# A change to a kernel

A Trainium2 kernel in raw Bass. Each change is traced through the code before it is run; then its result is given, and at the end why.

## The inputs

The reference program's inputs, by name, type and shape:

~~~text
L0_attn_a_x: float32 [8, 512, 128]
L0_attn_a_qkv_w: float32 [384, 128]
L0_attn_a_qkv_b: float32 [384]
L0_attn_a_proj_w: float32 [128, 128]
L0_attn_a_proj_b: float32 [128]
L0_attn_b_Wq: float32 [16, 128, 64]
L0_attn_b_Wk: float32 [16, 128, 64]
L0_attn_b_Wv: float32 [16, 128, 64]
L0_attn_b_Wo: float32 [16, 64, 128]
L0_attn_b_bq: float32 [16, 64]
L0_attn_b_bk: float32 [16, 64]
L0_attn_b_bv: float32 [16, 64]
L0_attn_b_bo: float32 [128]
L0_ffn_ln_gamma: float32 [128]
L0_ffn_ln_beta: float32 [128]
L0_ffn_fc1_q: int32 [128, 512]
L0_ffn_fc1_scales: float32 [1, 512]
L0_ffn_fc1_bias: float32 [512]
L0_ffn_fc2_q: int32 [512, 128]
L0_ffn_fc2_scales: float32 [4, 128]
L0_ffn_fc2_bias: float32 [128]
~~~

## The kernel

This version passes the check below. Parts that the changes do not touch are left out, as marked.

~~~python
from contextlib import ExitStack
import numpy as np
import concourse.bass as bass
from concourse import mybir
F32 = mybir.dt.float32
F32R = mybir.dt.float32r
BF16 = mybir.dt.bfloat16
I32 = mybir.dt.int32
ALU = mybir.AluOpType
ACT = mybir.ActivationFunctionType
AX = mybir.AxisListType
P = 128
D = 128
B, N = 8, 512
TT = N // P
BANK = 512
EPS = 1e-5
HA, DA = 16, 8
GH = 4
NG = HA // GH
HB, DB = 16, 64
NP = HB // 2
FF = 512
# ... lines 24 to 29 left out
def wait(eng, sem, v):
    if fits(v):
        eng.wait_ge(sem, v)
def waits(eng, met, *pairs):
    for _, n in pairs:
        if not isinstance(n, int):
            eng.compute_val(n)
    eng.wait_ge(*met)
    for sem, n in pairs:
        wait(eng, sem, n)
def mean_and_variance(nc, dve, stats_done, n, x_of_tile, stats, mv, consts):
    for t in range(TT):
        last = nc.vector.bn_stats(stats[:, t, :], x_of_tile(t))
# ... lines 43 to 45 left out
        last = nc.vector.bn_aggr(mv[:, t, :], stats[:, t, :])
# ... lines 47 to 53 left out
        last = nc.vector.tensor_scalar(out[:, t, :], x_of_tile(t), mv[:, t, 0:1], rstd[:, t:t + 1],
                                       ALU.subtract, ALU.mult)
    return last
def phase_a_inputs(nc, X, IDENT, d, scratch):
    q_d, k_d, v_d = scratch
    with ExitStack() as ctx:
        sb = lambda n, s, t: ctx.enter_context(nc.sbuf_tensor(n, s, t))
        ps = lambda n, s, t: ctx.enter_context(nc.psum_tensor(n, s, t))
        sem = lambda n: ctx.enter_context(nc.semaphore(n))
        W = sb("wa_raw", [P, 5, P], F32)
        WH = sb("wa_hi", [P, 4, P], F32R)
        WL = sb("wa_lo", [P, 4, P], F32R)
        BQK = sb("qk_bias", [P, 4], F32)
        BV = sb("v_bias", [P, P], F32)
# ... lines 68 to 74 left out
        XT = sb("xt", [P, N], F32)
        XTH = sb("xt_hi", [P, N], F32R)
        XTL = sb("xt_lo", [P, N], F32R)
# ... lines 78 to 83 left out
        pT = ps("p_xt", [P, N], F32)
        pQ = ps("p_qk", [P, 4, N], F32)
        pV = ps("p_v", [P, TT, P], F32)
        w_in = sem("a0_w_in")
        x_in = sem("a0_x_in")
        w_split = sem("a0_w_split")
# ... lines 90 to 206 left out
        def _(dve):
# ... lines 208 to 214 left out
            def stage_rest(c, ahead):
# ... lines 216 to 223 left out
                for g in range(NG):
                    src = pV[:, :, g * 32:(g + 1) * 32].rearrange("p t (h d) -> p t h d", h=GH)
                    bias = BV[:, g * 32:(g + 1) * 32].rearrange("p (h d) -> p h d", h=GH)
# ... lines 227 to 248 left out
def phase_a_attention(nc, IDENT, d, scratch, o_d):
    q_d, k_d, v_d = scratch
    SLOTS = B * NG
    with ExitStack() as ctx:
        sb = lambda n, s, t: ctx.enter_context(nc.sbuf_tensor(n, s, t))
        ps = lambda n, s, t: ctx.enter_context(nc.psum_tensor(n, s, t))
        sem = lambda n: ctx.enter_context(nc.semaphore(n))
# ... lines 256 to 260 left out
        NM = [sb(f"neg_max{r}", [P, TT, GH], F32) for r in range(2)]
        NMF = sb("neg_max_rows", [GH, N], F32)
        ZERO = sb("zero", [GH, N], F32)
        NMH = sb("neg_max_hi", [GH, N], F32R)
        NML = sb("neg_max_lo", [GH, N], F32R)
        OT = sb("o_t", [P, N], F32)
        SEL = sb("select_rows", [P, 36], F32)
        RD = sb("recip_den", [P, 4, GH], F32)
        OX = [sb(f"o_rows{r}", [32, GH, 16, DA], F32) for r in range(2)]
        pM = ps("p_max", [P, 2, N], F32)
        pS = [ps(f"p_scores{u}", [P, 2, N], F32) for u in range(2)]
        pO = ps("p_out", [P, N], F32)
        pX = ps("p_misc", [P, N], F32)
        stacks_set = sem("a_stacks_set")
# ... lines 275 to 277 left out
        sm_reduced = sem("a_sm_reduced")
        nm_turned = sem("a_nm_turned")
        nm_copied = sem("a_nm_copied")
        nm_split = sem("a_nm_split")
        st_filled = sem("a_st_filled")
        exp_done = sem("a_exp")
        pv_done = sem("a_pv")
# ... lines 285 to 301 left out
        def _(sp):
            sp.wait_ge(stacks_set, 5)
            def load(b, g):
                wait(sp, pv_done, (b * NG + g - NG) * TT + TT)
                sp.dma_start(Q[g][0:32].bitcast(F32), q_d[b, g * GH:(g + 1) * GH].rearrange("h r n -> r h n"))\
                    .then_inc(loaded[g], 16)
                sp.dma_start(K[g][0:32].bitcast(F32), k_d[b, g * GH:(g + 1) * GH].rearrange("h r n -> r h n"))\
                    .then_inc(loaded[g], 16)
                sp.dma_start(V[g][:], v_d[b, :, g]).then_inc(loaded[g], 16)
            def rows(b, g):
# ... lines 312 to 337 left out
        def _(pool):
            def split(b, g):
                n = b * NG + g
                pool.wait_ge(nm_copied, n + 1)
                pb, pg = batch_of(b, g, -1)
                wait(pool, rows_in[pg], (pb + 1) * 32)
                nc.gpsimd.tensor_tensor(NMH[:], NMF[:], ZERO[:], ALU.add).then_inc(nm_split, 1)
                pool.wait_ge(nm_split, n * 2 + 1)
                nc.gpsimd.tensor_tensor(NML[:], NMF[:], NMH[:].bitcast(F32), ALU.subtract).then_inc(nm_split, 1)
# ... lines 347 to 354 left out
        def _(pe):
            def smax_unit(b, g, h, qt):
                n = (b * NG + g) * 16 + h * TT + qt
                if h == 0 and qt == 0:
                    pe.wait_ge(loaded[g], (b + 1) * 48)
                wait(pe, sm_reduced, n - 1)
                nc.tensor.matmul(pM[:, qt % 2, :], Q[g][0:32, h, qt * P:(qt + 1) * P], K[g][0:32, h, :],
                                 start=True, stop=True).then_inc(sm_filled, 1)
# ... lines 363 to 371 left out
            def pv(b, g, kt):
                s = b * NG + g
                pe.wait_ge(exp_done, s * 8 + kt * 2 + 2)
                if kt == 0:
                    wait(pe, ot_copied, s)
                for h in range(GH):
                    last = nc.tensor.matmul(pO[32 * h:32 * h + 32, :], V[g][:, kt, h, :], PR[kt][:, h, :],
                                            start=(kt == 0), stop=(kt == TT - 1), skip_group_check=True)
                last.then_inc(pv_done, 1)
            def turn_max(b, g):
                s = b * NG + g
                pe.wait_ge(sm_reduced, s * 16 + 16)
                wait(pe, o_done, s - 2)
                for qt in range(TT):
                    last = nc.tensor.transpose(pX[0:GH, qt * P:(qt + 1) * P], NM[g % 2][:, qt, :], IDENT[:])
                last.then_inc(nm_turned, 1)
# ... lines 388 to 400 left out
            def body(b, first, last):
                for g in range(NG):
# ... lines 403 to 405 left out
                    ahead = not (last and g >= NG - 2)
# ... lines 407 to 454 left out
            def body(b, first, last):
                for g in range(NG):
                    for kt in range(TT):
                        exp_unit(b, g, kt, 0)
                        if kt == 0 and not (first and g == 0):
                            copy_out(*batch_of(b, g, -1))
                        exp_unit(b, g, kt, 1)
                        if kt == 0 and not (last and g == NG - 1):
                            copy_max(*batch_of(b, g, 1))
# ... lines 464 to 467 left out
        def _(dve):
            def reduce_unit(b, g, h, qt):
# ... lines 470 to 473 left out
                nc.vector.tensor_reduce(NM[g % 2][:, qt, h:h + 1], pM[:, qt % 2, :], AX.X, ALU.max,
                                        negate=True).then_inc(sm_reduced, 1)
            def finish(b, g):
# ... lines 477 to 479 left out
                nc.vector.reciprocal(RD[:], o[:, :, 32:36]).then_inc(o_recip, 1)
# ... lines 481 to 483 left out
                for m in range(4):
                    part = slice(32 * m, 32 * m + 32)
                    dst = OX[g % 2][:, :, m:16:4, :].rearrange("r h k d -> r k h d")
# ... lines 487 to 489 left out
            def body(b, first, last):
                for g in range(NG):
                    ahead = not (last and g >= NG - 2)
                    for h in range(GH):
                        if ahead:
                            for qt in range(TT):
                                reduce_unit(*batch_of(b, g, 2), h, qt)
                        if h == 1 and not (first and g == 0):
                            finish(*batch_of(b, g, -1))
# ... lines 499 to 501 left out
            last.then_inc(stacks_set, 1)
            dve.wait_ge(stacks_set, 1)
            for g in range(NG):
                nc.vector.memset(K[g][32:34].bitcast(F32), 1.0).then_inc(stacks_set, 1)
# ... lines 506 to 511 left out
def phase_ffn(nc, X, IDENT, d, name, attn=None, tail=None, out=None):
    with ExitStack() as ctx:
        sb = lambda n, s, t: ctx.enter_context(nc.sbuf_tensor(f"{name}_{n}", s, t))
        ps = lambda n, s, t: ctx.enter_context(nc.psum_tensor(f"{name}_{n}", s, t))
        sem = lambda n: ctx.enter_context(nc.semaphore(f"{name}_{n}"))
        Q1 = sb("fc1_q", [P, FF], I32)
# ... lines 518 to 539 left out
        pT = ps("p_t", [P, N], F32)
        pF = ps("p_f", [P, 2, N], F32)
        pZ = ps("p_z", [P, TT, P], F32)
        w_in = sem("w_in")
        w_deq = sem("w_deq")
        w_split = sem("w_split")
# ... lines 546 to 577 left out
        if tail is not None:
# ... lines 579 to 583 left out
            BV = sb("v_b", [P, NP], F32)
# ... lines 585 to 592 left out
            XTH = sb("xt_hi", [P, N], F32R)
            XTL = sb("xt_lo", [P, N], F32R)
# ... lines 595 to 617 left out
        def tiles(c):
# ... lines 619 to 627 left out
        def _(sp):
            sp.dma_start(Q1[:], d["fc1_q"]).then_inc(w_in, 16)
            sp.dma_start(S1[:], d["fc1_s"].partition_broadcast(P)).then_inc(w_in, 16)
            sp.dma_start(Q2[:], d["fc2_q"].rearrange("(f p) n -> p f n", p=P)).then_inc(w_in, 16)
            sp.dma_start(S2[:], d["fc2_s"].partition_broadcast(P)).then_inc(w_in, 16)
            sp.dma_start(GB[:], d["gb"]).then_inc(w_in, 16)
            sp.dma_start(B1[:], d["b1"]).then_inc(w_in, 16)
            sp.dma_start(B2[:], d["b2"].partition_broadcast(P)).then_inc(w_in, 16)
            if attn is not None:
                sp.dma_start(WP[:], d["wp"]).then_inc(w_in, 16)
                sp.dma_start(PB[:], d["bp"].partition_broadcast(P)).then_inc(w_in, 16)
            if tail is not None:
                sp.dma_start(WV[:], d["wv2"]).then_inc(w_in, 16)
                sp.dma_start(WO[:], d["wo"].rearrange("(p r) n -> r p n", r=P)).then_inc(w_in, 16)
                sp.dma_start(BV[:], d["bv2"]).then_inc(w_in, 16)
                sp.dma_start(BO[:], d["bo"].partition_broadcast(P)).then_inc(w_in, 16)
# ... lines 644 to 649 left out
            def keep(c):
                if tail is not None:
                    waits(sp, (w_in, 16 * W_LOADS), (xt_hi, c + 1))
                    sp.dma_start(XTH_all[:, bass.ds(c * N, N)].bitcast(F32), XTH[:].bitcast(F32)).then_inc(xt_kept, 16)
                    waits(sp, (w_in, 16 * W_LOADS), (xt_lo, c + 1))
                    sp.dma_start(XTL_all[:, bass.ds(c * N, N)].bitcast(F32), XTL[:].bitcast(F32)).then_inc(xt_kept, 16)
# ... lines 656 to 660 left out
            def body(c, ahead, behind):
                if ahead:
                    load_o(c + 1)
                if behind:
                    keep(c - 1)
# ... lines 666 to 669 left out
            if out is not None:
                with sp.Fori(0, B) as c:
                    sp.wait_ge(x_new, c + 1)
                    sp.dma_start(out[c].rearrange("(t p) d -> p t d", p=P), X[:, tiles(c), :]).then_inc(stored, 16)
                sp.wait_ge(stored, 16 * B)
        @block.gpsimd
        def _(pool):
            def bias_x(c):
                nc.gpsimd.tensor_tensor(X[:, tiles(c), :], X[:, tiles(c), :],
                                        PB[:].unsqueeze(1).broadcast_to([P, TT, P]), ALU.add).then_inc(biased, 1)
            def roots(c):
                def step(k, ins):
                    ins.then_inc(ln_root, 1)
                    waits(pool, (pool_set, 1), (ln_root, c * 5 + k))
                waits(pool, (pool_set, 1), (ln_mv, c + 1), (xn_ready, c))
# ... lines 685 to 692 left out
            def residual(c):
# ... lines 694 to 696 left out
                waits(pool, (pool_set, 1), (xs_ready, c + 1), (x_new, c))
                nc.gpsimd.tensor_tensor(XR[:], XS[:], X[:, tiles(c), :], ALU.add).then_inc(xr_ready, 1)
            def first(c):
# ... lines 700 to 703 left out
            def root3(c):
                waits(pool, (pool_set, 1), (ln3_mv, c + 1))
                nc.gpsimd.tensor_scalar(ve3[:], mv3[:, :, 1], EPS, None, ALU.add).then_inc(ln3_root, 1)
                pool.wait_ge(ln3_root, c + 1)
                nc.gpsimd.tensor_tensor(rstd3[:], ve3[:], minus_half[:], ALU.pow).then_inc(ln3_rstd, 1)
            def bias_out(c):
                waits(pool, (pool_set, 1), (xn3_ready, c + 1))
# ... lines 711 to 713 left out
            def body(c, ahead, behind):
                if ahead:
                    if attn is not None:
                        bias_x(c + 1)
                    roots(c + 1)
                if tail is not None:
                    root3(c)
                if ahead:
                    residual(c + 1)
                if tail is not None:
                    bias_out(c)
            nc.gpsimd.memset(minus_half[:], -0.5).then_inc(pool_set, 1)
            pool.wait_ge(pool_set, 1)
            pool.wait_ge(w_in, 16 * W_LOADS)
# ... lines 728 to 732 left out
        def _(act):
            def copy_ot(c):
                act.wait_ge(ot_turned, c + 1)
                wait(act, proj_done, c)
                nc.scalar.activation(OT[:], pT[:], ACT.Copy).then_inc(ot_copied, 1)
# ... lines 738 to 749 left out
            def turn_hi(c):
# ... lines 751 to 753 left out
                nc.scalar.activation(XTH[:], pT3[:], ACT.Copy).then_inc(xt_hi, 1)
            def v_left(c, t):
# ... lines 756 to 758 left out
                nc.scalar.activation(V[:, t, 0:N], pV[:, 0, :], ACT.Copy).then_inc(v_act, 1)
            def first(c):
# ... lines 761 to 763 left out
            def body(c, ahead, behind):
                if behind and tail is not None:
                    turn_hi(c - 1)
                silu(c, 0)
                silu(c, 1)
                if ahead and attn is not None:
                    copy_ot(c + 1)
                silu(c, 2)
                silu(c, 3)
                if behind and tail is not None:
                    for t in range(TT):
                        v_left(c - 1, t)
                if ahead:
                    copy_ht(c + 1)
# ... lines 778 to 782 left out
            act.wait_ge(w_in, 16 * W_LOADS)
            over_batches(act, first, None, body, behind)
        @block.tensor
        def _(pe):
# ... lines 787 to 792 left out
            def project(c):
                pe.wait_ge(ot_copied, c + 1)
                wait(pe, x_mid, c)
                for t in range(TT):
                    last = nc.tensor.matmul(pP[:, t, :], OT[:, t * P:(t + 1) * P], WP[:], start=True, stop=True)
                last.then_inc(proj_done, 1)
# ... lines 799 to 830 left out
            def values(c, t):
# ... lines 832 to 834 left out
                xt = slice(t * P, (t + 1) * P)
                for half in range(2):
                    w = slice(half * N, (half + 1) * N)
                    wait(pe, (v_act, v_dve)[half], c * TT + t)
# ... lines 839 to 842 left out
            def first(c):
# ... lines 844 to 847 left out
            def body(c, ahead, behind):
                if behind and tail is not None:
                    turn_xt(c - 1)
                fc1(c, 0)
                fc1(c, 1)
                if ahead and attn is not None:
                    turn_ot(c + 1)
                fc1(c, 2)
                fc1(c, 3)
                if ahead and attn is not None:
                    project(c + 1)
                if behind and tail is not None:
                    values(c - 1, 0)
                    values(c - 1, 1)
                fc2(c)
                if behind and tail is not None:
                    values(c - 1, 2)
                    values(c - 1, 3)
                if ahead:
                    turn_h(c + 1)
# ... lines 868 to 872 left out
            pe.wait_ge(w_split, 2 if tail is None else 4)
            pe.wait_ge(w_in, 16 * W_LOADS)
# ... lines 875 to 880 left out
            over_batches(pe, first, None, body, behind)
        @block.vector
        def _(dve):
            def x_middle(c):
                dve.wait_ge(proj_done, c + 1)
                dve.wait_ge(biased, c + 1)
                nc.vector.tensor_tensor(X[:, tiles(c), :], pP[:], X[:, tiles(c), :], ALU.add).then_inc(x_mid, 1)
            def tile_of(c):
                return lambda t: X[:, c * TT + t, :]
            def ln(c):
                if attn is not None:
                    x_middle(c)
                    waits(dve, (w_in, 16 * W_LOADS), (x_mid, c + 1), (ln_rstd, c * 2))
                else:
                    waits(dve, (w_in, 16 * W_LOADS), (ln_rstd, c * 2))
                mean_and_variance(nc, dve, ln_stats, c, tile_of(c), stats, mv, (w_in, 16 * W_LOADS)).then_inc(ln_mv, 1)
# ... lines 897 to 902 left out
            def split_h(c):
# ... lines 904 to 907 left out
                nc.vector.tensor_tensor(HTL[:], HT[:], HTH[:].bitcast(F32), ALU.subtract).then_inc(ht_lo, 1)
            def x_final(c):
                dve.wait_ge(fc2_done, c + 1)
                dve.wait_ge(xr_ready, c + 1)
                nc.vector.scalar_tensor_tensor(X[:, tiles(c), :], pZ[:], 0.5, XR[:], ALU.mult, ALU.add)\
                    .then_inc(x_new, 1)
            def ln3(c):
                waits(dve, (w_in, 16 * W_LOADS), (x_new, c + 1), (ln3_rstd, c))
                mean_and_variance(nc, dve, ln3_stats, c, tile_of(c), stats3, mv3, (w_in, 16 * W_LOADS)).then_inc(ln3_mv, 1)
# ... lines 917 to 920 left out
            def turn_lo(c):
# ... lines 922 to 924 left out
                nc.vector.tensor_tensor(XTL[:], pT3[:], XTH[:].bitcast(F32), ALU.subtract).then_inc(xt_lo, 1)
# ... lines 926 to 930 left out
            def first(c):
# ... lines 932 to 934 left out
            def body(c, ahead, behind):
                if behind and tail is not None:
                    turn_lo(c - 1)
                if ahead:
                    ln(c + 1)
                if behind and tail is not None:
                    v_right(c - 1, 0)
                    v_right(c - 1, 1)
                if ahead:
                    norms(c + 1)
                x_final(c)
                if tail is not None:
                    ln3(c)
                if behind and tail is not None:
                    v_right(c - 1, 2)
                    v_right(c - 1, 3)
                if tail is not None:
                    norm3(c)
                if ahead:
                    split_h(c + 1)
# ... lines 955 to 959 left out
            dve.wait_ge(w_in, 16 * W_LOADS)
            nc.vector.scalar_tensor_tensor(W1[:], Q1[:], -128.0, S1[:], ALU.add, ALU.mult).then_inc(w_deq, 1)
            nc.vector.scalar_tensor_tensor(W2[:], Q2[:], -128.0, S2[:], ALU.add, ALU.mult).then_inc(w_deq, 1)
            nc.vector.tensor_scalar(B2[:], B2[:], 0.5, None, ALU.mult).then_inc(w_deq, 3)
            dve.wait_ge(w_deq, 5)
            nc.vector.tensor_copy(W1H[:], W1[:]).then_inc(w_split, 1)
            dve.wait_ge(w_split, 1)
            nc.vector.tensor_tensor(W1L[:], W1[:], W1H[:].bitcast(F32), ALU.subtract).then_inc(w_split, 1)
            if tail is not None:
                nc.vector.tensor_copy(WVH[:], WV[:]).then_inc(w_split, 1)
                dve.wait_ge(w_split, 3)
                nc.vector.tensor_tensor(WVL[:], WV[:], WVH[:].bitcast(F32), ALU.subtract).then_inc(w_split, 1)
                for j in range(NP):
                    last = nc.vector.tensor_copy(BVB[:, j, :], BV[:, j:j + 1].broadcast_to([P, P]))
                last.then_inc(bias_wide, 1)
                dve.wait_ge(bias_sum, 1)
                nc.vector.tensor_tensor(BOV[:], pV[:, 0, 0:P], BO[:], ALU.add).then_inc(bias_total, 1)
            over_batches(dve, first, None, body, behind)
def phase_b_attention(nc, X, IDENT, d, XTH, XTL, v_d):
    with ExitStack() as ctx:
        sb = lambda n, s, t: ctx.enter_context(nc.sbuf_tensor(f"b_{n}", s, t))
        ps = lambda n, s, t: ctx.enter_context(nc.psum_tensor(f"b_{n}", s, t))
        sem = lambda n: ctx.enter_context(nc.semaphore(f"b_{n}"))
        K2R = 96
        R = range(2)
        WQK = [sb(f"w{r}", [P, 2, P], F32) for r in R]
        WH = [sb(f"w_hi{r}", [P, 2, P], F32R) for r in R]
        WL = [sb(f"w_lo{r}", [P, 2, P], F32R) for r in R]
        V = [sb(f"v{r}", [P, TT, P], F32) for r in R]
        Q1 = [sb(f"q1_{r}", [P, 2, N], F32R) for r in R]
        K1 = [sb(f"k1_{r}", [P, 2, N], F32R) for r in R]
        Q2 = [sb(f"q2_{r}", [K2R, 2, N], F32R) for r in R]
        K2 = [sb(f"k2_{r}", [K2R, 2, N], F32R) for r in R]
# ... lines 993 to 999 stand in the diff
        MK = sb("mask_k", [P, 3 * P], BF16)
        PA = [sb(f"probs_a{h}", [P, 2, N], F32) for h in R]
        PB = [sb(f"probs_b{h}", [P, N], F32) for h in R]
        DS = [sb(f"den_sum{h}", [P, N - P], F32) for h in R]
# ... lines 1004 to 1016 stand in the diff
        w_in = [sem(f"w_in{r}") for r in R]
        v_in = [sem(f"v_in{r}") for r in R]
        w_split = sem("w_split")
        q_mm = sem("q_mm")
        k_mm = sem("k_mm")
        hi_done = sem("hi")
        lo_done = sem("lo")
        copied = [sem(f"copied{r}") for r in R]
        sm_filled = sem("sm_filled")
        sm_reduced = sem("sm_reduced")
        nm_turned = sem("nm_turned")
        nm_split = sem("nm_split")
        rows_in = [sem(f"rows_in{r}") for r in R]
        st_filled = sem("st_filled")
        exp_done = sem("exp")
# ... lines 1032 to 1037 stand in the diff
        x_added = sem("x_added")
# ... lines 1039 to 1051 stand in the diff
            return (m, 0) if r == 1 else (m - 1, 1)
        def batch(m):
            return m // HALF
        def pair(m, r):
            return (m % HALF) * 2 + r
        def span(start, n):
            return slice(start, start + n) if isinstance(start, int) else bass.ds(start, n)
        @block.sync
        def _(sp):
# ... lines 1061 to 1098 stand in the diff
            def split(m, r):
                i = 2 * m + r
                pool.wait_ge(w_in[r], (m + 1) * 16)
                wait(pool, k_mm, i - 1)
                nc.gpsimd.tensor_tensor(WH[r][:], WQK[r][:], ZERO[:], ALU.add).then_inc(w_split, 1)
# ... lines 1104 to 1115 stand in the diff
                    for k in range(2):
# ... lines 1117 to 1139 stand in the diff
        @block.tensor
        def _(pe):
# ... lines 1142 to 1173 stand in the diff
                bank = pM[:, qt % 2, :]
                nc.tensor.matmul(bank[:, 0:n], Q1[r][:, h, qt * P:(qt + 1) * P], K1[r][:, h, 0:n],
                                 start=True, stop=False)
                nc.tensor.matmul(bank[:, qt * P:(qt + 1) * P], EYE[:], MQ[:], start=False, stop=True)\
                    .then_inc(sm_filled, 1)
# ... lines 1179 to 1185 stand in the diff
                    n = N - q0
                    bank = pA[:, kt * N:kt * N + n] if part == 0 else pB[:, (kt - 2) * 256:(kt - 2) * 256 + n]
                    keys = slice(kt * P, (kt + 1) * P)
                    nc.tensor.matmul(bank, K1[r][:, h, keys], Q1[r][:, h, q0:N], start=True, stop=False)
                    nc.tensor.matmul(bank, K2[r][:, h, keys], Q2[r][:, h, q0:N], start=False, stop=False)
                    if kt < 3:
                        last = nc.tensor.matmul(bank[:, 0:P], EYE[:], MK[:, P:2 * P], start=False, stop=True)
                    else:
                        last = nc.tensor.matmul(bank, EYE[:], MK[:, 0:2 * P], start=False, stop=True)
                last.then_inc(st_filled, 1)
            def pv(m, r, kt):
                i = 2 * m + r
                pe.wait_ge(exp_done, i * 4 + (3 if kt < 2 else 4))
                if kt == 0:
                    pe.wait_ge(v_in[r], (m + 1) * 16)
                    wait(pe, z_done, i)
                for h in R:
                    probs = PA[h][:, kt, 0:N - kt * P] if kt < 2 else \
                        PB[h][:, (kt - 2) * 256 + (kt - 2) * P:(kt - 1) * 256]
                    last = nc.tensor.matmul(pZ[h * DB:(h + 1) * DB, kt * P:N], V[r][:, kt, h * DB:(h + 1) * DB],
                                            probs, start=(kt == 0), stop=(kt == TT - 1), skip_group_check=True)
# ... lines 1207 to 1253 stand in the diff
            for h in R:
# ... lines 1255 to 1272 stand in the diff
                i = 2 * m + r
# ... lines 1274 to 1305 stand in the diff
                                                   hi[r][0:DB, h, :].bitcast(F32), ALU.add, ALU.subtract)\
                        .then_inc(lo_done, 1)
            def reduce_unit(m, r, h, qt):
                i = 2 * m + r
                dve.wait_ge(sm_filled, i * 8 + h * 4 + qt + 1)
                if h == 0 and qt == 0:
                    wait(dve, nm_turned, i - 1)
                nc.vector.tensor_reduce(NM[r][:, qt, h:h + 1], pM[:, qt % 2, 0:(qt + 1) * P], AX.X, ALU.max,
                                        negate=True).then_inc(sm_reduced, 1)
            def split_max(m, r):
                i = 2 * m + r
                dve.wait_ge(nm_turned, i + 1)
                if r == 0:
# ... lines 1319 to 1333 stand in the diff
            def add_out(m, r):
# ... lines 1335 to 1356 stand in the diff
            last_set.then_inc(stacks_set, 1)
            dve.wait_ge(stacks_set, 1)
            for r in R:
                last_set = nc.vector.memset(K2[r][DB:DB + 2].bitcast(F32), 1.0)
            last_set.then_inc(stacks_set, 1)
            dve.wait_ge(const_in, 48)
            low(0, 0, 0)
            low(0, 0, 1)
            for h in R:
                for qt in range(TT):
                    reduce_unit(0, 0, h, qt)
            split_max(0, 0)
            over_slots(dve, body)
            normalize_z(B * HALF - 1, 1)
            add_out(B * HALF - 1, 1)
def program(nc, d, out):
    q_d = nc.dram_tensor("q_stacks", (B, HA, 4 * DA, N), F32).ap()
    k_d = nc.dram_tensor("k_stacks", (B, HA, 4 * DA, N), F32).ap()
    va_d = nc.dram_tensor("v_first", (B, P, NG, TT, GH, 32), F32).ap()
    vb_d = nc.dram_tensor("v_second", (B, NP, P, TT, P), F32).ap()
    o_d = nc.dram_tensor("o_first", (HA, B, 32, P), F32).ap()
    with nc.sbuf_tensor("x", [P, B * TT, P], F32) as X, nc.sbuf_tensor("ident", [P, P], F32) as IDENT:
        phase_a_inputs(nc, X, IDENT, d, (q_d, k_d, va_d))
        phase_a_attention(nc, IDENT, d, (q_d, k_d, va_d), o_d)
        with nc.sbuf_tensor("xt_all_hi", [P, B * N], F32R) as XTH, nc.sbuf_tensor("xt_all_lo", [P, B * N], F32R) as XTL:
            phase_ffn(nc, X, IDENT, d, "f1", attn=o_d, tail=(XTH, XTL, vb_d))
            phase_b_attention(nc, X, IDENT, d, XTH, XTL, vb_d)
        phase_ffn(nc, X, IDENT, d, "f2", out=out)
def lay_out(i):
    wq, wk, wv = np.split(i["L0_attn_a_qkv_w"], 3, axis=0)
    bq, bk, bv = np.split(i["L0_attn_a_qkv_b"], 3)
    half = np.arange(D).reshape(HA, DA)
    half = np.roll(half, DA // 2, axis=1).reshape(D)
# ... lines 1390 to 1399 left out
    return {
        "x": c(i["L0_attn_a_x"]),
        "wa": c(np.stack([wq.T, wq[half].T, wk.T, wk[half].T, wv.T], 1)),
        "bqk": c(np.stack([bq, bq[half], bk, bk[half]], 1)),
# ... lines 1404 to 1416 left out
        "wqk2": c(np.stack([i["L0_attn_b_Wq"].transpose(1, 0, 2).reshape(D, NP, P),
                            i["L0_attn_b_Wk"].transpose(1, 0, 2).reshape(D, NP, P)], 2)),
        "wv2": c(i["L0_attn_b_Wv"].transpose(1, 0, 2).reshape(D, HB * DB)),
        "wo": c(i["L0_attn_b_Wo"].reshape(HB * DB, D)),
# ... lines 1421 to 1436 left out
~~~

## The check

Each version is built for the chip and then run in the instruction-level simulator with its race detector on. The run must end, and the outputs must be finite and agree with the reference within bounds. A version can fail by a data race, a semaphore race, a deadlock, NaN or inf, wrong values, a read of memory that it has not written, or a refusal by the build. The simulator fills memory that was never written with NaN and refuses most reads of bytes that still belong to an earlier tile.

## Change 1, to the kernel above

~~~diff
--- before.py
+++ after.py
@@ -993,7 +993,8 @@
         BQ = sb("bq", [DB, HB], F32)
         BK = sb("bk", [DB, HB], F32)
         WO = sb("wo", [P, NP, P], F32)
-        ONES = sb("ones", [P, DB], F32)
+        GATHER = sb("gather_den", [P, 2, 32], F32)
+        SPREAD = sb("spread_den", [P, TT, P], F32)
         ZERO = sb("zero", [P, 2, P], F32)
         EYE = sb("eye", [P, P], BF16)
         MQ = sb("mask_q", [P, P], BF16)
@@ -1004,13 +1005,15 @@
         NM = [sb(f"neg_max{r}", [P, TT, 2], F32) for r in R]
         NMH = sb("neg_max_hi", [2, N], F32R)
         NML = sb("neg_max_lo", [2, N], F32R)
-        RD = sb("recip_den", [P, N], F32)
+        RDC = sb("recip_den", [P, P], F32)
+        RD = sb("recip_den_rows", [P, N], F32)
         Z = [sb(f"z{r}", [P, N], F32) for r in R]
         pM = ps("p_max", [P, 2, N], F32)
         pA = ps("p_scores_a", [P, 2 * N], F32)
         pB = ps("p_scores_b", [P, N], F32)
         pZ = ps("p_z", [P, N], F32)
-        pU = [ps(f"p_misc{u}", [P, N], F32) for u in R]
+        pO = ps("p_out", [P, N], F32)
+        pT = ps("p_max_rows", [2, N], F32)
         const_in = sem("const_in")
         masks_set = sem("masks_set")
         stacks_set = sem("stacks_set")
@@ -1032,6 +1035,8 @@
         den_step = sem("den_step")
         pv_done = sem("pv")
         den_done = sem("den")
+        den_spread = sem("den_spread")
+        rd_copied = sem("recip_copied")
         recip_done = sem("recip")
         z_done = sem("z")
         wo_done = sem("wo_mm")
@@ -1039,13 +1044,13 @@
         block = ctx.enter_context(nc.Block())
         HALF = NP // 2
         def over_slots(eng, body):
-            body(0, 0, True, False)
-            body(0, 1, False, False)
+            body(0, 0, True, False, True)
+            body(0, 1, False, False, True)
             with eng.Fori(1, B * HALF - 1) as m:
-                body(m, 0, False, False)
-                body(m, 1, False, False)
-            body(B * HALF - 1, 0, False, False)
-            body(B * HALF - 1, 1, False, True)
+                body(m, 0, False, False, True)
+                body(m, 1, False, False, True)
+            body(B * HALF - 1, 0, False, False, False)
+            body(B * HALF - 1, 1, False, True, False)
         def next_of(m, r):
             return (m, 1) if r == 0 else (m + 1, 0)
         def before(m, r):
@@ -1061,38 +1066,40 @@
             sp.dma_start(BQ[:], d["bq2"]).then_inc(const_in, 16)
             sp.dma_start(BK[:], d["bk2"]).then_inc(const_in, 16)
             sp.dma_start(WO[:], d["wo"].rearrange("(j r) n -> r j n", r=P)).then_inc(const_in, 16)
-            def load(m, r):
-                i = 2 * m + r
+            def load_w(m, r):
+                now = pair(m, r) if isinstance(m, int) else sp.snap(pair(m, r))
+                waits(sp, (stacks_set, 2), (w_split, 2 * (2 * m + r) - 2))
+                sp.dma_start(WQK[r][:], d["wqk2"][:, now]).then_inc(w_in[r], 16)
+            def load_v(m, r):
                 now = pair(m, r) if isinstance(m, int) else sp.snap(pair(m, r))
                 rows_of = batch(m) if isinstance(m, int) else sp.snap(batch(m))
-                waits(sp, (stacks_set, 2), (w_split, 2 * i - 2))
-                sp.dma_start(WQK[r][:], d["wqk2"][:, now]).then_inc(w_in[r], 16)
-                waits(sp, (stacks_set, 2), (pv_done, 4 * i - 4))
+                waits(sp, (stacks_set, 2), (pv_done, 4 * (2 * m + r) - 4))
                 sp.dma_start(V[r][:], v_d[rows_of, now]).then_inc(v_in[r], 16)
             def copy_high(m, r):
-                i = 2 * m + r
-                sp.wait_ge(hi_done, 4 * i + 2)
+                sp.wait_ge(hi_done, 6 * (2 * m + r) + 2)
                 sp.dma_start(Q2[r][0:DB].bitcast(F32), Q1[r][0:DB].bitcast(F32)).then_inc(copied[r], 16)
-                sp.wait_ge(hi_done, 4 * i + 4)
-                sp.dma_start(K1[r][DB:2 * DB].bitcast(F32), K1[r][0:DB].bitcast(F32)).then_inc(copied[r], 16)
             def rows(m, r):
                 i = 2 * m + r
                 sp.wait_ge(nm_split, 2 * i + 1)
                 sp.dma_start(Q2[r][DB:DB + 1].bitcast(F32), NMH[:].bitcast(F32)).then_inc(rows_in[r], 16)
                 sp.wait_ge(nm_split, 2 * i + 2)
                 sp.dma_start(Q2[r][DB + 1:DB + 2].bitcast(F32), NML[:].bitcast(F32)).then_inc(rows_in[r], 16)
-            def body(m, r, first, last):
+            def body(m, r, first, last, ahead):
+                n = next_of(m, r)
+                if ahead:
+                    load_w(m + 1, r)
                 if not last:
-                    n = next_of(m, r)
-                    copy_high(*n)
-                    if not (isinstance(m, int) and m == B * HALF - 1):
-                        load(m + 1, r)
+                    load_v(*n)
                     rows(*n)
+                if ahead:
+                    copy_high(m + 1, r)
             sp.wait_ge(stacks_set, 2)
             for r in R:
-                load(0, r)
+                load_w(0, r)
+            load_v(0, 0)
             copy_high(0, 0)
             rows(0, 0)
+            copy_high(0, 1)
             over_slots(sp, body)
         @block.gpsimd
         def _(pool):
@@ -1104,12 +1111,14 @@
                 pool.wait_ge(w_split, 2 * i + 1)
                 nc.gpsimd.tensor_tensor(WL[r][:], WQK[r][:], WH[r][:].bitcast(F32), ALU.subtract)\
                     .then_inc(w_split, 1)
-            def body(m, r, first, last):
-                i = 2 * m + r
+            def body(m, r, first, last, ahead):
+                i = 2 * m + r
+                if ahead:
+                    split(m + 1, r)
                 for h in R:
                     n = i * 6 + h * 3
                     pool.wait_ge(exp_done, i * 4 + h * 2 + 1)
-                    wait(pool, den_done, i * 2 + h - 1)
+                    wait(pool, den_done, i)
                     nc.gpsimd.tensor_tensor(DS[h][:], PA[h][:, 0, P:N], PA[h][:, 1, 0:N - P], ALU.add)\
                         .then_inc(den_step, 1)
                     pool.wait_ge(exp_done, i * 4 + h * 2 + 2)
@@ -1117,23 +1126,26 @@
                         pool.wait_ge(den_step, n + k + 1)
                         nc.gpsimd.tensor_tensor(DS[h][:, P:N - P], DS[h][:, P:N - P],
                                                 PB[h][:, k * 256:k * 256 + 256], ALU.add).then_inc(den_step, 1)
-                if not last:
-                    if r == 0:
-                        split(m + 1, 0) if not (isinstance(m, int) and m == B * HALF - 1) else None
-                    else:
-                        split(m + 1, 1)
             nc.gpsimd.memset(MQ[:], MASKED).then_inc(masks_set, 1)
             nc.gpsimd.memset(MK[:, 0:2 * P], MASKED).then_inc(masks_set, 1)
-            nc.gpsimd.memset(ONES[:], 1.0).then_inc(masks_set, 1)
+            nc.gpsimd.memset(SPREAD[:], 1.0).then_inc(masks_set, 1)
+            nc.gpsimd.memset(GATHER[:], 0.0).then_inc(masks_set, 1)
             nc.gpsimd.memset(EYE[:], 1.0).then_inc(masks_set, 1)
             nc.gpsimd.memset(ZERO[:], 0.0).then_inc(masks_set, 1)
-            pool.wait_ge(masks_set, 5)
+            pool.wait_ge(masks_set, 6)
             nc.gpsimd.affine_select(out=MQ[:], in_=MQ[:], compare_op=ALU.is_gt, fill=0.0, base=0,
                                     pattern=[[1, P]], channel_multiplier=-1).then_inc(masks_set, 1)
             nc.gpsimd.affine_select(out=MK[:, P:2 * P], in_=MK[:, P:2 * P], compare_op=ALU.is_gt, fill=0.0,
                                     base=0, pattern=[[-1, P]], channel_multiplier=1).then_inc(masks_set, 1)
             nc.gpsimd.affine_select(out=EYE[:], in_=EYE[:], compare_op=ALU.is_equal, fill=0.0, base=0,
                                     pattern=[[-1, P]], channel_multiplier=1).then_inc(masks_set, 1)
+            nc.gpsimd.affine_select(out=SPREAD[:].rearrange("p t (h c) -> p t h c", h=2),
+                                    in_=SPREAD[:].rearrange("p t (h c) -> p t h c", h=2),
+                                    compare_op=ALU.is_equal, fill=0.0, base=0,
+                                    pattern=[[-32, TT], [-16, 2], [0, DB]], channel_multiplier=1)\
+                .then_inc(masks_set, 1)
+            nc.gpsimd.memset(GATHER[:, 0, 0:16], 1.0).then_inc(masks_set, 1)
+            nc.gpsimd.memset(GATHER[:, 1, 16:32], 1.0).then_inc(masks_set, 1)
             for r in R:
                 split(0, r)
             over_slots(pool, body)
@@ -1142,32 +1154,26 @@
             def project(m, r, qk):
                 i = 2 * m + r
                 pe.wait_ge(w_split, 2 * i + 2)
-                if qk == 0:
-                    wait(pe, nm_split, 2 * i)
-                    wait(pe, recip_done, i - 1)
-                else:
-                    wait(pe, x_added, i - 2)
+                wait(pe, sm_reduced, 8 * i - 1 + qk)
                 xt = span(batch(m) * N, N)
-                u = pU[1 - qk]
-                nc.tensor.matmul(u[:], WH[r][:, qk, :], XTH[:, xt], start=True, stop=False)
-                nc.tensor.matmul(u[:], WL[r][:, qk, :], XTH[:, xt], start=False, stop=False)
-                nc.tensor.matmul(u[:], WH[r][:, qk, :], XTL[:, xt], start=False, stop=True)\
+                u = pM[:, qk, :]
+                nc.tensor.matmul(u, WH[r][:, qk, :], XTH[:, xt], start=True, stop=False)
+                nc.tensor.matmul(u, WL[r][:, qk, :], XTH[:, xt], start=False, stop=False)
+                nc.tensor.matmul(u, WH[r][:, qk, :], XTL[:, xt], start=False, stop=True)\
                     .then_inc((q_mm, k_mm)[qk], 1)
-            def out_product(m, r, projected):
+            def out_product(m, r):
                 i = 2 * m + r
                 pe.wait_ge(z_done, i + 1)
-                pe.wait_ge(hi_done, 4 * projected)
-                pe.wait_ge(lo_done, 4 * projected)
-                wait(pe, x_added, i)
                 for t in range(TT):
-                    last = nc.tensor.matmul(pU[0][:, t * P:(t + 1) * P], Z[r][:, t * P:(t + 1) * P],
+                    last = nc.tensor.matmul(pO[:, t * P:(t + 1) * P], Z[r][:, t * P:(t + 1) * P],
                                             WO[:, pair(m, r), :], start=True, stop=True)
                 last.then_inc(wo_done, 1)
             def smax_unit(m, r, h, qt):
                 i = 2 * m + r
-                if qt == 0:
-                    if h == 0:
-                        pe.wait_ge(copied[r], (m + 1) * 32)
+                if h == 0 and qt == 0:
+                    pe.wait_ge(hi_done, i * 6 + 4)
+                    pe.wait_ge(lo_done, i * 4 + 2)
+                elif h == 0 and qt == 1:
                     pe.wait_ge(lo_done, i * 4 + 4)
                 wait(pe, sm_reduced, i * 8 + h * 4 + qt - 1)
                 n = max((qt + 1) * P, 256)
@@ -1179,7 +1185,10 @@
             def scores(m, r, h, part):
                 i = 2 * m + r
                 if h == 0 and part == 0:
+                    pe.wait_ge(copied[r], (m + 1) * 16)
                     pe.wait_ge(rows_in[r], (m + 1) * 32)
+                if h == 0 and part == 1:
+                    wait(pe, recip_done, i)
                 wait(pe, exp_done, i * 4 + h * 2 + part - 1)
                 for kt in (2 * part, 2 * part + 1):
                     q0 = min(kt * P, 256)
@@ -1207,47 +1216,60 @@
                 last.then_inc(pv_done, 1)
             def denominators(m, r):
                 i = 2 * m + r
+                pe.wait_ge(exp_done, i * 4 + 4)
                 for h in R:
                     pe.wait_ge(den_step, i * 6 + h * 3 + 3)
-                    rows = pU[1][h * DB:(h + 1) * DB, :]
-                    nc.tensor.matmul(rows[:, 0:P], ONES[:], PA[h][:, 0, 0:P], start=True, stop=True)
-                    nc.tensor.matmul(rows[:, P:N], ONES[:], DS[h][:], start=True, stop=True).then_inc(den_done, 1)
+                    for t in range(TT):
+                        sums = PA[h][:, 0, 0:P] if t == 0 else DS[h][:, (t - 1) * P:t * P]
+                        last = nc.tensor.matmul(pB[32 * t:32 * t + 32, 0:P], GATHER[:, h, :], sums,
+                                                start=(h == 0), stop=(h == 1), skip_group_check=True)
+                last.then_inc(den_done, 1)
+            def spread(m, r):
+                i = 2 * m + r
+                pe.wait_ge(recip_done, i + 1)
+                wait(pe, x_added, i)
+                for t in range(TT):
+                    last = nc.tensor.matmul(pO[:, t * P:(t + 1) * P], SPREAD[:, t, :], RDC[:],
+                                            start=True, stop=True)
+                last.then_inc(den_spread, 1)
             def turn_max(m, r):
                 i = 2 * m + r
                 pe.wait_ge(sm_reduced, i * 8 + 8)
-                pe.wait_ge(hi_done, 4 * i + 4)
+                wait(pe, nm_split, 2 * i)
                 for qt in range(TT):
-                    last = nc.tensor.transpose(pU[1][0:2, qt * P:(qt + 1) * P], NM[r][:, qt, :], IDENT[:])
+                    last = nc.tensor.transpose(pT[:, qt * P:(qt + 1) * P], NM[r][:, qt, :], IDENT[:])
                 last.then_inc(nm_turned, 1)
-            def body(m, r, first, last):
-                nm_, nr = next_of(m, r)
+            def body(m, r, first, last, ahead):
+                n = next_of(m, r)
+                def smax(h, *tiles):
+                    if not last:
+                        for qt in tiles:
+                            smax_unit(*n, h, qt)
+                scores(m, r, 0, 0)
+                if not first:
+                    spread(*before(m, r))
+                scores(m, r, 0, 1)
+                smax(0, 0, 1)
+                scores(m, r, 1, 0)
+                smax(0, 2, 3)
+                if not first:
+                    out_product(*before(m, r))
+                scores(m, r, 1, 1)
+                smax(1, 0, 1)
+                pv(m, r, 0)
+                smax(1, 2)
+                pv(m, r, 1)
+                smax(1, 3)
+                pv(m, r, 2)
                 if not last:
-                    project(nm_, nr, 0)
-                scores(m, r, 0, 0)
-                if not last:
-                    project(nm_, nr, 1)
-                scores(m, r, 0, 1)
-                scores(m, r, 1, 0)
-                if not first:
-                    out_product(*before(m, r), 2 * m + r + (1 if last else 2))
-                scores(m, r, 1, 1)
-                pv(m, r, 0)
-                if not last:
-                    for h in R:
-                        for qt in range(TT):
-                            smax_unit(nm_, nr, h, qt)
-                            if h == 1 and qt == 0:
-                                pv(m, r, 1)
-                    turn_max(nm_, nr)
-                else:
-                    pv(m, r, 1)
-                pv(m, r, 2)
+                    turn_max(*n)
+                if ahead:
+                    project(m + 1, r, 0)
+                    project(m + 1, r, 1)
                 pv(m, r, 3)
-                if not last:
-                    pe.wait_ge(nm_split, (2 * m + r + 1) * 2 + 2)
                 denominators(m, r)
             pe.wait_ge(const_in, 48)
-            pe.wait_ge(masks_set, 8)
+            pe.wait_ge(masks_set, 12)
             pe.wait_ge(stacks_set, 2)
             project(0, 0, 0)
             project(0, 0, 1)
@@ -1255,18 +1277,28 @@
                 for qt in range(TT):
                     smax_unit(0, 0, h, qt)
             turn_max(0, 0)
+            project(0, 1, 0)
+            project(0, 1, 1)
             over_slots(pe, body)
-            out_product(B * HALF - 1, 1, 2 * B * HALF)
+            spread(B * HALF - 1, 1)
+            out_product(B * HALF - 1, 1)
         @block.scalar
         def _(act):
-            def high(m, r, qk):
-                i = 2 * m + r
-                act.wait_ge((q_mm, k_mm)[qk], i + 1)
-                wait(act, st_filled, 4 * (i - 1))
-                dst, bias = ((Q1, BQ), (K1, BK))[qk]
-                for h in R:
-                    nc.scalar.activation(dst[r][0:DB, h, :], pU[1 - qk][h * DB:(h + 1) * DB, :], ACT.Identity,
-                                         bias=bias[:, bias_col(m, r, h)]).then_inc(hi_done, 1)
+            def high(m, r):
+                i = 2 * m + r
+                for qk, dst, bias in ((0, Q1, BQ), (1, K1, BK)):
+                    act.wait_ge((q_mm, k_mm)[qk], i + 1)
+                    wait(act, st_filled, 4 * (i - 1))
+                    for h in R:
+                        for half in range(1 + qk):
+                            nc.scalar.activation(dst[r][half * DB:(half + 1) * DB, h, :],
+                                                 pM[h * DB:(h + 1) * DB, qk, :], ACT.Identity,
+                                                 bias=bias[:, bias_col(m, r, h)]).then_inc(hi_done, 1)
+            def copy_recip(m, r):
+                i = 2 * m + r
+                act.wait_ge(den_spread, i + 1)
+                wait(act, z_done, i)
+                nc.scalar.activation(RD[:], pO[:], ACT.Copy).then_inc(rd_copied, 1)
             def bias_col(m, r, h):
                 return span(pair(m, r) * 2 + h, 1)
             def exp_unit(m, r, h, part):
@@ -1274,32 +1306,32 @@
                 act.wait_ge(st_filled, i * 4 + h * 2 + part + 1)
                 if part == 0:
                     wait(act, pv_done, 4 * i)
-                    wait(act, den_done, 2 * i)
+                    wait(act, den_done, i)
                     nc.scalar.activation(PA[h][:].rearrange("p a n -> p (a n)")[:, 0:2 * N - P], pA[:, 0:2 * N - P],
                                          ACT.Exp, scale=SCALE_B).then_inc(exp_done, 1)
                 else:
                     nc.scalar.activation(PB[h][:], pB[:], ACT.Exp, scale=SCALE_B).then_inc(exp_done, 1)
-            def body(m, r, first, last):
-                n = next_of(m, r)
-                if not last:
-                    high(*n, 0)
+            def body(m, r, first, last, ahead):
                 exp_unit(m, r, 0, 0)
-                if not last:
-                    high(*n, 1)
+                if not first:
+                    copy_recip(*before(m, r))
                 exp_unit(m, r, 0, 1)
                 exp_unit(m, r, 1, 0)
                 exp_unit(m, r, 1, 1)
+                if ahead:
+                    high(m + 1, r)
             act.wait_ge(const_in, 48)
-            high(0, 0, 0)
-            high(0, 0, 1)
+            high(0, 0)
+            high(0, 1)
             over_slots(act, body)
+            copy_recip(B * HALF - 1, 1)
         @block.vector
         def _(dve):
             def low(m, r, qk):
                 i = 2 * m + r
                 for h in R:
-                    dve.wait_ge(hi_done, i * 4 + qk * 2 + h + 1)
-                    src, hi, bias = ((pU[1], Q1, BQ), (pU[0], K1, BK))[qk]
+                    dve.wait_ge(hi_done, i * 6 + (h + 1 if qk == 0 else 2 * h + 4))
+                    src, hi, bias = ((pM[:, 0, :], Q1, BQ), (pM[:, 1, :], K1, BK))[qk]
                     dst = Q1[r][DB:2 * DB, h, :] if qk == 0 else K2[r][0:DB, h, :]
                     nc.vector.scalar_tensor_tensor(dst, src[h * DB:(h + 1) * DB, :],
                                                    bias[:, span(pair(m, r) * 2 + h, 1)],
@@ -1319,15 +1351,18 @@
                     wait(dve, rows_in[1], m * 32)
                 else:
                     dve.wait_ge(rows_in[0], (m + 1) * 32)
-                nc.vector.tensor_copy(NMH[:], pU[1][0:2, :]).then_inc(nm_split, 1)
+                nc.vector.tensor_copy(NMH[:], pT[:]).then_inc(nm_split, 1)
                 dve.wait_ge(nm_split, 2 * i + 1)
-                nc.vector.tensor_tensor(NML[:], pU[1][0:2, :], NMH[:].bitcast(F32), ALU.subtract)\
+                nc.vector.tensor_tensor(NML[:], pT[:], NMH[:].bitcast(F32), ALU.subtract)\
                     .then_inc(nm_split, 1)
+            def recip_den(m, r):
+                i = 2 * m + r
+                dve.wait_ge(den_done, i + 1)
+                wait(dve, den_spread, i)
+                nc.vector.reciprocal(RDC[:], pB[:, 0:P]).then_inc(recip_done, 1)
             def normalize_z(m, r):
                 i = 2 * m + r
-                dve.wait_ge(den_done, 2 * i + 2)
-                nc.vector.reciprocal(RD[:], pU[1][:]).then_inc(recip_done, 1)
-                dve.wait_ge(recip_done, i + 1)
+                dve.wait_ge(rd_copied, i + 1)
                 dve.wait_ge(pv_done, 4 * i + 4)
                 wait(dve, wo_done, i - 1)
                 nc.vector.tensor_tensor(Z[r][:], pZ[:], RD[:], ALU.mult).then_inc(z_done, 1)
@@ -1335,22 +1370,24 @@
                 i = 2 * m + r
                 dve.wait_ge(wo_done, i + 1)
                 xb = X[:, span(batch(m) * TT, TT), :]
-                nc.vector.tensor_tensor(xb, pU[0][:].rearrange("p (t n) -> p t n", t=TT), xb, ALU.add)\
+                nc.vector.tensor_tensor(xb, pO[:].rearrange("p (t n) -> p t n", t=TT), xb, ALU.add)\
                     .then_inc(x_added, 1)
-            def body(m, r, first, last):
+            def body(m, r, first, last, ahead):
                 n = next_of(m, r)
-                if not first:
-                    normalize_z(*before(m, r))
                 if not last:
                     low(*n, 0)
                     low(*n, 1)
                 if not first:
-                    add_out(*before(m, r))
-                if not last:
-                    for h in R:
+                    normalize_z(*before(m, r))
+                for h in R:
+                    if not last:
                         for qt in range(TT):
                             reduce_unit(*n, h, qt)
+                    if h == 0 and not first:
+                        add_out(*before(m, r))
+                if not last:
                     split_max(*n)
+                recip_den(m, r)
             for r in R:
                 nc.vector.memset(Q2[r][:].bitcast(F32), 0.0)
                 last_set = nc.vector.memset(K2[r][:].bitcast(F32), 0.0)
~~~

### Trace

1. Hunks in order.
- SBUF: `ONES` out; `GATHER` [P,2,32], `SPREAD` [P,TT,P], `RDC` [P,P] in.
- PSUM: `pU` (2 banks) replaced by `pO` and `pT`.
- Semaphores `den_spread`, `rd_copied` added; bodies gain `ahead`.
- sync: `load` split into `load_w`/`load_v`; `copy_high` loses the K1 copy, `hi_done` goes to 6 per slot, `copied` to 16.
- gpsimd: `split` moves to the body's head; `den_done` counts per slot; new masks, `masks_set` total 12.
- tensor: projections go to `pM`; `denominators` writes `pB`; `spread` is new.
- scalar: `high` writes K1 twice; `copy_recip` is new.
- vector: `low` reads `pM`; `recip_den` is new; the order changes.

2. Space. PSUM banks: pM 2, pA 2, pB 1, pZ 1, pO 1, pT 1, which is 8. SBUF per partition: GATHER 256 B + SPREAD 2048 + RDC 512 − ONES 256 = +2560 B. The growth is small.

3. Masks. Six memsets precede `wait_ge(masks_set, 6)`: MQ, MK, SPREAD, GATHER, EYE, ZERO. Then four selects and two memsets give 12, which PE awaits. The GATHER rewrites follow the full wait of 6. SPREAD keeps 1 where p − 32t − 16h = 0, so its column block (t,h) picks partition 32t+16h. GATHER columns 0..15 sum h=0 and 16..31 sum h=1. Thus pB rows 32t+16h hold the denominator of tile t, head h. The spread product `SPREAD[:,t,:].T @ RDC` has out[h*64+c, n] = RDC[32t+16h, n], the right value at columns t*P+n. All 128 rows of pB are written, so no reciprocal is of stale data; GATHER columns cover every row with one head.

4. Does accumulation in pB survive? For each t the h=0 matmul has start, h=1 does not. Outputs lie in quadrant t, columns 0:P, and the zero region is bank × quadrant t. Within one quadrant only one group is open, so no bits are lost. Row count is 32, at starts 0/32/64/96, as the Trainium skill's tensor engine page asks of column tiles. These outputs share one bank but lie in different quadrants.

5. pB hazards. `denominators(i)` waits `exp_done` 4i+4, so both PB exps have read pB. Next, `scores(i+1,0,part 1)` waits `recip_done, i+1` before overwriting. recip_den(i) waits `den_done` i+1. pB columns 256..511 unaffected. Scores part 1, h=0 also waits exp_done 4(i+1)+0. Closed.

6. RDC: recip_den(i) waits `den_spread, i`, meaning spreads 0..i−1 done. Good. Spread(i−1) waits recip_done i.

7. pO chain. Spread(j) waits `x_added, j`, so add_out(j−1) has read pO. copy_recip(j) waits den_spread j+1 and z_done j for RD reuse. out_product(j) waits z_done j+1, which follows rd_copied j+1, so the ACT read is over. add_out(j) waits wo_done. Z[r] reuse: wo_done j−1, so product j−2 finished. Closed.

8. pM: who shares it? project(i+? ) runs for slot j = 2(m+1)+r = i+2, in body i, after turn_max(i+1). Its waits: `sm_reduced, 8j−1+qk`. At that point reductions through slot i+1 = j−1 total 8j. qk=0 waits 8j−1: the last even-qt reduce (qt=2 of h=1) is unit number 8j−1, so bank 0 is free; qk=1 waits 8j. Closed. Also project(0,0,0) waits −1, where `wait` presumably skips by `fits`, whose body is left out; project(0,0,1) waits 0 likewise.

9. pM after projection: smax(j,0,0) overwrites bank 0. It waits hi_done 6j+4 and lo_done 4j+2. hi order in `high`: qk=0 gives increments 1,2; qk=1 with h=0 halves 3,4; h=1 halves 5,6. At 6j+4, only K1 of head 0 is complete, enough for h=0 units. Bank 0's readers: ACT Q increments 1,2, and DVE low qk=0 giving lo 1,2. Closed. qt=1 writes bank 1: it needs K readers finished. lo_done 4j+4 implies low(qk=1,h=1), which waits hi `2*1+4`=6. So hi 6 is done, and K1 of head 1 too, transitively. Closed.

10. low with K: waits 2h+4: h=0 → 4, h=1 → 6. It reads K1[0:DB], half 0, incremented at 3 or 5; fine. But ACT and DVE both read pM. low(qk=0,h=0) waits hi 6j+1, then DVE reads bank 0 partitions 0:64 while ACT's next reads partitions 64:128 of bank 0: other quadrants. low(qk=0,h=1) waits 2: ACT then is on bank 1. low(qk=1,h=0) after 4: ACT on partitions 64:128. low h=1 after 6. No collision. ACT writes K1 half 1 from partitions h*64, as the earlier projection read did with shifted partitions.

11. But is low placed early enough to order with later ACT work? In the body, low(*n) for slot i+1 runs at the head of DVE body i, whereas high(i+2) runs at the end of ACT body i. high(i+1) was done in body i−1. The pM of slot i+1 was projected in PE body i−1. For body(0,0): project(0,1) and high(0,1) are in the prologues. project(0,1,0) waits sm_reduced 7, which the DVE prologue supplies. Consistent.

12. ACT's high(j) writes Q1[r], K1[r] for slot j while scores of slot j−2 used them: `wait(st_filled, 4(j−1))` covers all score matmuls of slot j−2 and smax(j−2) before them. Slot j−2 = i in the same body; st_filled 4i+4 is reached. Q2 from copy_high(j): K2's writer low(j) in body i+1 on DVE overwrites K2[r] rows 0:DB, with scores of slot j−2 read earlier; hi_done of j, awaited by low, follows st_filled 4(j−1). For Q1 low rows the same. Q2[0:DB] copying waits hi_done 6j+2, also after st_filled. The smax matmul reads Q1 against K1 with both halves, so lo_done 4j+2 covers Q low rows and hi 4 both K halves of head 0.

13. Head 1 of Q1 for smax h=1: hi 6j+2 and lo 4j+2, met. K2 and Q2 in `scores`: K2 lo 4j+4 was awaited by PE at qt==1; copied[r] (m+1)*16. rows_in (m+1)*32. Rows copies write Q2[r][DB:DB+2] for slot i+1 after nm_split; that split follows turn_max(i+1), itself after PE's scores(i). Slot i−1, same r, finished earlier. Fine.

14. DMA semaphore counts: copied 16 per same-r slot; successive copies on a ring pair are separated by hi_done waits that follow st_filled of the prior use, and scores awaited copied. The count cannot be mixed. load_w: w_in[r] next increment waits w_split 2(2m+r)−2 with its new m: for slot j, 2j−2 = splits through slot j−2, so WQK[r] is free. load_v(i+1) waits pv_done 4i, so V of slot i−1 is used. Good. WH[r] overwrite by split(j) waits k_mm j−1, projections through j−2. Good.

15. Sync queue order in body i: load_w(i+2), load_v(i+1), rows(i+1), copy_high(i+2). rows(i+1) needs nm_split, DVE body i. That needs reductions of i+1, PE body i, without needing anything later on SP except w_in (issued), v_in for i. copy_high(i+2) needs high at ACT body i's end. Scores(i+1) need copied(i+1), issued in body i−1. Closed.

16. Deadlock in body i on the engines. PE: scores(0,0); spread(i−1) needs recip_done i, from DVE body i−1's end, after den_done i at PE body i−1's end. Scores(0,1) needs the same. smax(0,0) needs low(i+1), at DVE body i's head, no later PE needed. out_product(i−1) needs z_done: DVE normalize follows low, needs rd_copied, ACT second in body after exp(0,0). smax h=0 2,3 precede it and need reduces for units 0 and 1, yet DVE runs normalize before reduces; normalize needs only pv_done 4i, wo_done i−2 (from an earlier PE body) and ACT. Fine. add_out after h=0 reduces needs wo_done, PE after smax(0,2..3); smax(1,0) needs reduce (0,2), smax(1,1) reduce (0,3); both before add_out. pv(0) waits z_done i, fine. turn_max waits nm_split 2(i+1): previous body. project(i+2) needs w_split, Pool at body i's head; Pool's split waits k_mm i+1, done in body i−1. Pool then needs exps only, and den_done i. Closed.

17. Does `den_done, i` protect PA and DS? exp part 0 waits pv_done 4i and den_done i; pool's DS write waits den_done i; PB exp follows. DS reads of PB by Pool for slot i−1 precede den_done i through den_step. Closed.

18. Turn_max writes pT [2,N]; split_max reads pT; the next turn waits nm_split 2i. Low(i+1) sits in DVE body before normalise. IDENT fp32 transpose as before. NM[r] overwrite keeps its nm_turned wait; slot i−2's turn is at count i−1. Tail: spread and out_product for the last slot, copy_recip and normalise exist; den_spread is produced. Last body with r=0 has `ahead` False: project for slot 2·B·HALF is skipped; for r=1 `last`, smax is skipped; prior slots matched.

19. PE operands: SPREAD/RDC and GATHER are F32 on both sides. `affine_select` with a 4-D view has pattern dims TT,2,DB matching the free dims. The left-out `first` and `fits` lines are unchanged. nm_split to rows: NMH reuse still waits rows_in[0] (m+1)*32 or [1] m*32.

20. Forecast: a pass. The riskiest new access is the projection in `pM` beside row maxima; `wait(pe, sm_reduced, 8 * i - 1 + qk)` and `lo_done, i * 4 + 4` close it.

Verdict before the run: it passes the check (chance of passing: 81 in 100).

### Result

The version passed the check.

## Why change 1 passed

A near version failed with a data race:

~~~text
PsumBankConflict: PSUM bank conflict (core 0): DVE READ(b_p_max) and the earlier Activation READ(b_p_max) both use PSUM bank 1, partitions 0-31, and nothing orders them: the earlier instruction is Activation instruction #449 and engine DVE is only synchronized with Activation instructions through #447.
Prior Instruction I-5737 : ACT Activation out=[dt.float32r@b_k1_0_set+65536:[[1024, 64], [1, 512]]] in=[dt.float32@b_p_max_set+512:[[1024, 64], [1, 512]], dt.float32@b_bk_set:[[16, 64], [1, 1]], 1, 0] func=ActivationFunctionType.Identity  update:S[b_hi]++1
[cut]
~~~

From that version to this one:

~~~diff
--- before.py
+++ after.py
@@ -1172,9 +1172,8 @@
                 i = 2 * m + r
                 if h == 0 and qt == 0:
-                    pe.wait_ge(hi_done, i * 6 + 5)
+                    pe.wait_ge(hi_done, i * 6 + 4)
                     pe.wait_ge(lo_done, i * 4 + 2)
                 elif h == 0 and qt == 1:
                     pe.wait_ge(lo_done, i * 4 + 4)
-                    pe.wait_ge(hi_done, i * 6 + 6)
                 wait(pe, sm_reduced, i * 8 + h * 4 + qt - 1)
                 n = max((qt + 1) * P, 256)
@@ -1288,13 +1287,12 @@
             def high(m, r):
                 i = 2 * m + r
-                for n, (qk, half) in enumerate(((0, 0), (1, 0), (1, 1))):
-                    if n < 2:
-                        act.wait_ge((q_mm, k_mm)[qk], i + 1)
-                        wait(act, st_filled, 4 * (i - 1))
-                    dst, bias = ((Q1, BQ), (K1, BK))[qk]
+                for qk, dst, bias in ((0, Q1, BQ), (1, K1, BK)):
+                    act.wait_ge((q_mm, k_mm)[qk], i + 1)
+                    wait(act, st_filled, 4 * (i - 1))
                     for h in R:
-                        nc.scalar.activation(dst[r][half * DB:(half + 1) * DB, h, :],
-                                             pM[h * DB:(h + 1) * DB, qk, :], ACT.Identity,
-                                             bias=bias[:, bias_col(m, r, h)]).then_inc(hi_done, 1)
+                        for half in range(1 + qk):
+                            nc.scalar.activation(dst[r][half * DB:(half + 1) * DB, h, :],
+                                                 pM[h * DB:(h + 1) * DB, qk, :], ACT.Identity,
+                                                 bias=bias[:, bias_col(m, r, h)]).then_inc(hi_done, 1)
             def copy_recip(m, r):
                 i = 2 * m + r
@@ -1333,5 +1331,5 @@
                 i = 2 * m + r
                 for h in R:
-                    dve.wait_ge(hi_done, i * 6 + qk * 2 + h + 1)
+                    dve.wait_ge(hi_done, i * 6 + (h + 1 if qk == 0 else 2 * h + 4))
                     src, hi, bias = ((pM[:, 0, :], Q1, BQ), (pM[:, 1, :], K1, BK))[qk]
                     dst = Q1[r][DB:2 * DB, h, :] if qk == 0 else K2[r][0:DB, h, :]
~~~

The easiest break was ACT and DVE both reading `pM` bank 1 while `high` writes K1 twice and `low` takes K's low part. Here `high` runs both halves of a head together: `hi_done` 6i+3 and 6i+4 are head 0, 6i+5 and 6i+6 head 1. `low` waits `2 * h + 4`, so DVE reads partitions 0-63 only after 6i+4, when any remaining ACT read is of partitions 64-127. It reads head 1 after 6i+6, when no ACT read is left.

The near version ran half 0 of both heads first, then half 1, and waited `qk * 2 + h + 1`. For K head 0 that is 6i+3, while increment 6i+5 still had ACT reading partitions 0-63 of bank 1. The message fits: DVE reads partitions 0-31, the ACT instruction #449 writes `b_k1_0` at +65536 from `b_p_max` +512, and DVE is synchronized only through #447, two ACT instructions earlier.

The rule is in the message and in the Trainium skill's PSUM page: two engines may not access one bank and 32-partition quadrant together, reads included. Different quadrants of one bank may overlap, which is what the new order relies on for head 1.

On a chip. No chip run of this version is shown, and a pass in the simulator leaves that open.

The trace in hindsight. The forecast was right. Step 10 decided it: with K waits of 4 and 6, ACT and DVE never share a quadrant of bank 1. Step 9's count agrees: 6j+4 completes both K1 halves of head 0. One detail of step 16 is false but harmless: the wait on `k_mm` i+1 needs projections only through slot i, and slot i is projected in body i-2 or in the prologue, not in body i-1, so the wait is met earlier than the step says. Step 8 rested on the left-out `fits` for the value -1 in slot 0; the pass agrees with its guess that the wait is skipped. The pass also agrees, in the simulator, with what the trace concluded on `pB` reuse in step 5 and on the absence of a deadlock in step 16. Step 20 named the projection and `lo_done` as the riskiest place, although the near version broke at the `hi_done` count in step 10. No second fault was named.

To carry over. When a copy is turned into a second read of the same PSUM bank by one engine, recount the semaphore value at which the last read of each 32-partition quadrant is done, and check that the other engine's wait reaches that value.
